# Image loads of the curvature-flow stage moved from the sync DMA queue to the gpsimd DMA queue

A Trainium2 kernel in raw Bass, reviewed for correctness before it was run.

## The reference

~~~python
import numpy as np
import jax
import jax.numpy as jnp
def _softmax(x, axis=-1):
    return jax.nn.softmax(x, axis=axis)
def _gelu(x):
    return jax.nn.gelu(x, approximate=True)
def _silu(x):
    return jax.nn.silu(x)
def _sigmoid(x):
    return jax.nn.sigmoid(x)
def _layernorm(x, axis=-1, eps=1e-5):
    m = jnp.mean(x, axis=axis, keepdims=True)
    v = jnp.var(x, axis=axis, keepdims=True)
    return (x - m) / jnp.sqrt(v + eps)
def _scatter_add(tgt, idx, src, axis=0):
    return tgt.at[idx].add(src)
def _segment_sum(src, seg, n):
    return jax.ops.segment_sum(src, seg, n)
kernel_name = 'mk_conv_seq_d2_conv_nchw16_79ad52'
def setup_inputs(seed: int = 0):
    np.random.seed(seed)
    _w = jnp.asarray
    def _rec_inputs():
        import jax
        import jax.numpy as jnp
        _gk = jax.random.key(seed)
        x = 0.0002103 + 1 * jax.random.normal(jax.random.fold_in(_gk, 1), (8, 16, 512, 512), jnp.float32)
        return x
    x = _rec_inputs()
    def _L0_conv_setup():
        import jax, jax.numpy as jnp
        import numpy as np
        SOBEL_X = jnp.array([[-1.0, 0.0, 1.0], [-2.0, 0.0, 2.0], [-1.0, 0.0, 1.0]], dtype=jnp.float32) / 8.0
        SOBEL_Y = jnp.array([[-1.0, -2.0, -1.0], [0.0, 0.0, 0.0], [1.0, 2.0, 1.0]], dtype=jnp.float32) / 8.0
        TIME_STEPS = 10
        DT = 0.01
        EPS = 1e-06
        def _dwconv(u, k2d):
            C = u.shape[1]
            k = jnp.broadcast_to(k2d[None, None], (C, 1, 3, 3))
            return jax.lax.conv_general_dilated(u, k, window_strides=(1, 1), padding=((1, 1), (1, 1)), dimension_numbers=('NCHW', 'OIHW', 'NCHW'), feature_group_count=C)
        def _derivs(u):
            ux = _dwconv(u, SOBEL_X)
            uy = _dwconv(u, SOBEL_Y)
            uxx = _dwconv(ux, SOBEL_X)
            uxy = _dwconv(ux, SOBEL_Y)
            uyy = _dwconv(uy, SOBEL_Y)
            c = lambda t: jnp.clip(t, -10.0, 10.0)
            return (c(ux), c(uy), c(uxx), c(uxy), c(uyy))
        key = jax.random.key(seed)
        x = jax.random.normal(key, (8, 16, 512, 512), dtype=jnp.float32)
        return {'x': x, 'alpha_param': jnp.float32(0.1), 'beta_param': jnp.float32(0.01)}
    _L0_conv_all = _L0_conv_setup()
    _L0_conv_in = {k: v for k, v in _L0_conv_all.items() if k in ('alpha_param', 'beta_param', )}
    del _L0_conv_all
    def _L1_conv_setup():
        import jax, jax.numpy as jnp
        import numpy as np
        def _conv2d_same(x, w, b):
            y = jax.lax.conv_general_dilated(x, w, window_strides=(1, 1), padding=((1, 1), (1, 1)), dimension_numbers=('NCHW', 'OIHW', 'NCHW'))
            return y + b[None, :, None, None]
        key = jax.random.key(seed)
        ks = jax.random.split(key, 5)
        B, C, H, W = (16, 16, 512, 512)
        K = 3
        bound = float(np.sqrt(1.0 / (C * K * K)))
        x = jax.random.normal(ks[0], (B, C, H, W), dtype=jnp.float32)
        w1 = jax.random.uniform(ks[1], (C, C, K, K), minval=-bound, maxval=bound, dtype=jnp.float32)
        b1 = jax.random.uniform(ks[2], (C,), minval=-bound, maxval=bound, dtype=jnp.float32)
        w2 = jax.random.uniform(ks[3], (C, C, K, K), minval=-bound, maxval=bound, dtype=jnp.float32)
        b2 = jax.random.uniform(ks[4], (C,), minval=-bound, maxval=bound, dtype=jnp.float32)
        return {'x': x, 'w1': w1, 'b1': b1, 'w2': w2, 'b2': b2}
    _L1_conv_all = _L1_conv_setup()
    _L1_conv_in = {k: v for k, v in _L1_conv_all.items() if k in ('w1', 'b1', 'w2', 'b2', )}
    del _L1_conv_all
    return {
        "x": x,
        "L0_conv_alpha_param": _L0_conv_in["alpha_param"],
        "L0_conv_beta_param": _L0_conv_in["beta_param"],
        "L1_conv_w1": _L1_conv_in["w1"],
        "L1_conv_b1": _L1_conv_in["b1"],
        "L1_conv_w2": _L1_conv_in["w2"],
        "L1_conv_b2": _L1_conv_in["b2"],
    }
def reference(x, L0_conv_alpha_param, L0_conv_beta_param, L1_conv_w1, L1_conv_b1, L1_conv_w2, L1_conv_b2):
    import jax
    import jax.numpy as jnp
    def _L0_conv_ref(x, alpha_param, beta_param):
        import jax, jax.numpy as jnp
        import numpy as np
        SOBEL_X = jnp.array([[-1.0, 0.0, 1.0], [-2.0, 0.0, 2.0], [-1.0, 0.0, 1.0]], dtype=jnp.float32) / 8.0
        SOBEL_Y = jnp.array([[-1.0, -2.0, -1.0], [0.0, 0.0, 0.0], [1.0, 2.0, 1.0]], dtype=jnp.float32) / 8.0
        TIME_STEPS = 10
        DT = 0.01
        EPS = 1e-06
        def _dwconv(u, k2d):
            C = u.shape[1]
            k = jnp.broadcast_to(k2d[None, None], (C, 1, 3, 3))
            return jax.lax.conv_general_dilated(u, k, window_strides=(1, 1), padding=((1, 1), (1, 1)), dimension_numbers=('NCHW', 'OIHW', 'NCHW'), feature_group_count=C)
        def _derivs(u):
            ux = _dwconv(u, SOBEL_X)
            uy = _dwconv(u, SOBEL_Y)
            uxx = _dwconv(ux, SOBEL_X)
            uxy = _dwconv(ux, SOBEL_Y)
            uyy = _dwconv(uy, SOBEL_Y)
            c = lambda t: jnp.clip(t, -10.0, 10.0)
            return (c(ux), c(uy), c(uxx), c(uxy), c(uyy))
        alpha = jnp.abs(alpha_param)
        beta = jnp.abs(beta_param)
        def step(u, _):
            ux, uy, uxx, uxy, uyy = _derivs(u)
            g2 = ux * ux + uy * uy
            denK = jnp.maximum(1.0 + g2, EPS)
            K = jnp.clip((uxx * uyy - uxy * uxy) / (denK * denK + EPS), -5.0, 5.0)
            denH = jnp.sqrt(1.0 + g2 + EPS)
            H = ((1.0 + uy * uy) * uxx - 2.0 * ux * uy * uxy + (1.0 + ux * ux) * uyy) / (2.0 * denH ** 3 + EPS)
            H = jnp.clip(H, -5.0, 5.0)
            diff = jnp.clip(alpha * K + beta * H, -1.0, 1.0)
            u = u + DT * diff
            u = jnp.pad(u[:, :, 1:-1, 1:-1], ((0, 0), (0, 0), (1, 1), (1, 1)), mode='edge')
            return (u, None)
        u, _ = jax.lax.scan(step, x, None, length=TIME_STEPS)
        return 0.7 * u + 0.3 * x
    def _L1_conv_ref(x, w1, b1, w2, b2):
        import jax, jax.numpy as jnp
        import numpy as np
        def _conv2d_same(x, w, b):
            y = jax.lax.conv_general_dilated(x, w, window_strides=(1, 1), padding=((1, 1), (1, 1)), dimension_numbers=('NCHW', 'OIHW', 'NCHW'))
            return y + b[None, :, None, None]
        out = _conv2d_same(x, w1, b1)
        out = jax.nn.relu(out)
        out = _conv2d_same(out, w2, b2)
        return out + x
    def _gn(v, G=8, eps=1e-5):
        B_, C_, H_, W_ = v.shape
        g = v.reshape(B_, G, C_ // G, H_, W_)
        m = jnp.mean(g, axis=(2, 3, 4), keepdims=True)
        s = jnp.var(g, axis=(2, 3, 4), keepdims=True)
        return ((g - m) / jnp.sqrt(s + eps)).reshape(v.shape)
    def _ln_c(v, eps=1e-6):
        m = jnp.mean(v, axis=1, keepdims=True)
        s = jnp.var(v, axis=1, keepdims=True)
        return (v - m) / jnp.sqrt(s + eps)
    def _ln_t(v, eps=1e-5):
        m = jnp.mean(v, axis=-1, keepdims=True)
        s = jnp.var(v, axis=-1, keepdims=True)
        return (v - m) / jnp.sqrt(s + eps)
    def _to_tokens(v):
        B_, C_, H_, W_ = v.shape
        return v.reshape(B_, C_, H_ * W_).transpose(0, 2, 1)
    def _from_tokens(t, like):
        B_, C_, H_, W_ = like.shape
        return t.transpose(0, 2, 1).reshape(B_, C_, H_, W_)
    x = _L0_conv_ref(x, L0_conv_alpha_param, L0_conv_beta_param)
    x = _L1_conv_ref(x, L1_conv_w1, L1_conv_b1, L1_conv_w2, L1_conv_b2)
    return x
_drawn_inputs = setup_inputs
def setup_inputs(seed=0):
    import zlib
    import numpy as np
    out = dict(_drawn_inputs(seed))
    spreads = {}
    factors = {'L1_conv_b1': 3.193}
    for name, (base, spread) in spreads.items():
        noise = np.random.default_rng([zlib.crc32(name.encode()), seed]).standard_normal(out[name].shape)
        drawn = base * np.exp(spread * noise) if base else spread * noise
        out[name] = jnp.asarray(drawn.astype(out[name].dtype))
    for name, factor in factors.items():
        out[name] = (out[name] * factor).astype(out[name].dtype)
    return out
~~~

## The kernel before

This version passed the check below.

Parts that the change does not touch are left out, as marked.

~~~python
import math
from contextlib import ExitStack
import concourse.bass as bass
from concourse import mybir
ALU = mybir.AluOpType
ACT = mybir.ActivationFunctionType
F32 = mybir.dt.float32
F32R = mybir.dt.float32r
P = 128
STEPS = 10
DT = 0.01
EPS = 1e-6
FIELD_CLIP = 10.0
CURVATURE_CLIP = 5.0
DIFF_CLIP = 1.0
KEEP, SKIP = 0.7, 0.3
PR, PC = 16, 8
PY, PX = 32, 64
COLS = PY * PX
WIDE = PX + 1
RUN = PY * WIDE
BEFORE = 1 + WIDE
SPLIT = BEFORE + RUN + BEFORE
SMOOTH, DIFF = [1, 2, 1], [-1, 0, 1]
# ... lines 25 to 30 left out
FIELDS = {
# ... lines 32 to 37 left out
ORDER = list(FIELDS)
# ... lines 39 to 48 left out
RING = ring_runs()
HALO = sum(n for _, _, n, _ in RING)
def stencil_matrices():
# ... lines 52 to 60 left out
    for f, name in enumerate(ORDER):
        down, across, divisor = FIELDS[name]
        reach = len(down) // 2
        for m, pixels in ((f, inside), (len(ORDER) + f, ring)):
            for k, (sr, sc) in enumerate(pixels):
                for o, (r, c) in enumerate(inside):
                    i, j = sr - r + reach, sc - c + reach
                    if 0 <= i < len(down) and 0 <= j < len(across):
                        out[k, m, o] = np.float32(down[i] * across[j] / divisor)
    for m, unit in ((-2, -1.0), (-1, 1.0)):
        out[:, m, :] = unit * np.eye(P, dtype=np.float32)
    return out
def curvature_flow(nc, keep, semaphores, x, alpha, beta, stencils, mixed, tame):
    B, _, C, _, _ = mixed.shape
    IMAGES = B * C
    SLOTS = 4
    CHUNKS = 2 * SLOTS
    ROUNDS = IMAGES // SLOTS
    HALF = COLS // 2
    BANK = 512
    ROWS = PY // 2
    BODY = 2 * CHUNKS
    MATRICES = 2 * len(ORDER)
    LAST_FIELD = "uxx"
    RINGS = 16 * len(RING)
    assert ROUNDS * SLOTS == IMAGES and C % SLOTS == 0
    with ExitStack() as ctx:
        path = "tame_" if tame else "any_"
        def sb(name, shape, dt=F32):
            return ctx.enter_context(nc.sbuf_tensor(path + name, shape, dt))
        def sem(name):
            if name not in semaphores:
                semaphores[name] = keep.enter_context(nc.semaphore(name))
            return semaphores[name]
        U = sb("U", [P, SLOTS, COLS])
        split = [sb(f"split{i}", [P, 2, SPLIT], F32R) for i in range(SLOTS)]
        halo = [sb(f"halo{j}", [HALO, 2, RUN], F32R) for j in range(2)]
        M = sb("M", [P, MATRICES, P], F32R)
        unit = sb("unit", [P, 2, P])
        stage = [sb(f"stage{j}", [P, COLS]) for j in range(2)]
        def pair(name):
            return [sb(f"{name}{j}", [P, HALF]) for j in range(2)]
        ux2, uy2, cross, uyy = pair("ux2"), pair("uy2"), pair("cross"), pair("uyy")
        slope = [sb(f"slope{j}", [P, 2, HALF]) for j in range(2)]
        uxy2 = sb("uxy2", [P, HALF])
        par = sb("par", [P, 4])
        a_raw, b_raw, a_dt, b_dt = (par[:, i:i + 1] for i in range(4))
        slot = [ctx.enter_context(nc.psum_tensor(f"{path}slot{i}", [P, HALF], F32)) for i in range(4)]
        ps = {"ux": slot[0], "uy": slot[1], "uyy": slot[0], "uxy": slot[1], "uxx": slot[2]}
        inverse = slot[3]
        params_in = sem("params_in")
        stencils_in = sem("stencils_in")
        stencils_rounded = sem("stencils_rounded")
        unit_in = sem("unit_in")
        zeroed = sem("zeroed")
        param_step = sem("param_step")
        x_in = [sem(f"x_in{k}") for k in range(CHUNKS)]
        stage_in = [sem(f"stage_in{j}") for j in range(2)]
        columns_done = [sem(f"columns_done{k}") for k in range(CHUNKS)]
        rows_done = [sem(f"rows_done{k}") for k in range(CHUNKS)]
        halo_in = [sem(f"halo_in{i}") for i in range(SLOTS)]
        stored = [sem(f"stored{j}") for j in range(2)]
        product = {n: sem(f"{n}_product") for n in ORDER}
        ready = {n: (product[n] if tame else sem(f"{n}_clipped")) for n in ORDER}
        ux_copied = sem("ux_copied")
        ux2_ready = sem("ux2_ready")
        uy2_ready = sem("uy2_ready")
        uyy_copied = sem("uyy_copied")
        uxy2_ready = sem("uxy2_ready")
        slope_ready = sem("slope_ready")
        slope2_ready = sem("slope2_ready")
        logs_ready = sem("logs_ready")
        power_ready = sem("power_ready")
        log_ready = sem("log_ready")
        inv_k_ready = sem("inv_k_ready")
        inv_h_ready = sem("inv_h_ready")
        cross_ready = sem("cross_ready")
        cross_term = sem("cross_term")
        uxx_term = sem("uxx_term")
        uyy_term = sem("uyy_term")
        prod_k = sem("prod_k")
        num_k_ready = sem("num_k_ready")
        sum_h = sem("sum_h")
        num_h_ready = sem("num_h_ready")
        k_ready = sem("k_ready")
        k_clipped = sem("k_clipped")
        h_ready = sem("h_ready")
        h_clipped = sem("h_clipped")
        k_added = sem("k_added")
        diff_sum = sem("diff_sum")
        diff_clipped = sem("diff_clipped")
        updated = sem("updated")
        hi_ready = sem("hi_ready")
        lo_ready = sem("lo_ready")
        scaled = sem("scaled")
        blended = sem("blended")
        stage_done, stage_free, split_whole = sem("stage_done"), sem("stage_free"), sem("split_whole")
        def half(c):
            return U[:, c % CHUNKS // 2, c % 2 * HALF:(c % 2 + 1) * HALF]
        def half_rows(c):
            return half(c).rearrange("p (y x) -> p y x", x=PX)
        def split_rows(c, part):
            inner = split[c % CHUNKS // 2][:, part, BEFORE:BEFORE + RUN].rearrange("p (y x) -> p y x", x=WIDE)
            return inner[:, c % 2 * ROWS:(c % 2 + 1) * ROWS, 0:PX]
        def halo_rows(c, part):
            rows = halo[c % 4 // 2][:, part, :].rearrange("p (y x) -> p y x", x=WIDE)
            return rows[:, c % 2 * ROWS:(c % 2 + 1) * ROWS, 0:PX]
        def staged(c):
            return stage[c % 4 // 2][:, c % 2 * HALF:(c % 2 + 1) * HALF]
        def done(t, c):
            return t + 2 * (c + 1)
        def split_done(t, c):
            return t + 2 * (c + 1) + BODY
        def exists(kind, c):
            return not (kind == "first" and c < 0) and not (kind == "tail" and c >= 0)
        def ends(kind, c):
            return (kind in ("closing", "last") and c >= 0) or (kind in ("opening", "tail") and c < 0)
        def goes_on(kind, c):
            return not (kind == "last" and c >= 0) and not (kind == "tail" and c < 0)
        def walk(eng, period):
            def body(t, kind, r=None):
                for k in range(CHUNKS):
                    period(t, k, kind, r)
            body(0, "first")
            with eng.Fori(BODY, (STEPS - 1) * BODY, BODY) as t:
                body(t, "middle")
            with eng.Fori(0, ROUNDS - 1) as r:
                body(r * (STEPS * BODY) + (STEPS - 1) * BODY, "closing", r)
                body(r * (STEPS * BODY) + STEPS * BODY, "opening", r)
                with eng.Fori((STEPS + 1) * BODY, (2 * STEPS - 1) * BODY, BODY) as t:
                    body(r * (STEPS * BODY) + t, "middle")
            body((ROUNDS * STEPS - 1) * BODY, "last", ROUNDS - 1)
            body(ROUNDS * STEPS * BODY, "tail", ROUNDS - 1)
        block = ctx.enter_context(nc.Block())
        @block.sync
        def _(sp):
            sp.dma_start(a_raw, alpha.partition_broadcast(P)).then_inc(params_in, 16)
            sp.dma_start(b_raw, beta.partition_broadcast(P)).then_inc(params_in, 16)
            sp.dma_start(stage[0][:, 0:MATRICES * P].rearrange("p (n m) -> p n m", m=P),
                         stencils[:, 0:MATRICES, :]).then_inc(stencils_in, 16)
            sp.dma_start(unit[:, :, :], stencils[:, MATRICES:, :]).then_inc(unit_in, 16)
            def load_half(r, k):
                sp.dma_start(half(k), x[bass.ds(r * SLOTS + k // 2, 1), :, k % 2 * HALF:(k % 2 + 1) * HALF].rearrange(
                    "o p c -> (o p) c")).then_inc(x_in[k], 16)
            def load_stage(r, i):
                sp.wait_ge(stored[i % 2], r * 32 + (i // 2 * 16 + 16))
                sp.sem_inc(stage_free, 1)
                sp.dma_start(stage[i % 2][:, :], x[bass.ds(r * SLOTS + i, 1), :, :].rearrange(
                    "o p c -> (o p) c")).then_inc(stage_in[i % 2], 16)
            def exchange(i, j):
                at = 0
                for first, step, n, shift in RING:
                    sp.dma_start(halo[j][at:at + n, :, :].bitcast(F32),
                                 split[i][first:first + (n - 1) * step + 1:step, :,
                                          BEFORE + shift:BEFORE + shift + RUN].bitcast(F32)).then_inc(halo_in[i], 16)
                    at += n
            def edge_columns(t, c):
                u = half_rows(c)
                sp.wait_ge(updated, done(t, c))
                signal = columns_done[c % CHUNKS]
                for edge, inner, px in ((0, 1, 0), (PC - 1, PC - 2, PX - 1)):
                    sp.dma_start(u[place(edge):P:PC, :, px:px + 1], u[place(inner):P:PC, :, px:px + 1],
                                 allow_slow_non_contiguous=True).then_inc(signal, 16)
            def edge_rows(t, c):
                u = half_rows(c)
                sp.wait_ge(columns_done[c % CHUNKS], t * 2 + (32 if c >= 0 else 0))
                signal = rows_done[c % CHUNKS]
                if c % 2 == 0:
                    sp.dma_start(u[0:PC, 0:1, :], u[PC:2 * PC, 0:1, :]).then_inc(signal, 16)
                else:
                    sp.dma_start(u[P - PC:P, ROWS - 1:ROWS, :], u[P - 2 * PC:P - PC, ROWS - 1:ROWS, :]).then_inc(signal, 16)
            def store(r, i):
                image = mixed[bass.ds(r // (C // SLOTS), 1), :, bass.ds(r % (C // SLOTS) * SLOTS + i, 1), :, :]
                sp.dma_start(image.rearrange("b r o g c -> (b r o) g c"), stage[i % 2][:, :]).then_inc(stored[i % 2], 16)
            def period(t, k, kind, r):
                closing = kind in ("closing", "last")
                c = k - 3
                if exists(kind, c) and ends(kind, c):
                    sp.wait_ge(blended, r * CHUNKS + (c % CHUNKS + 1))
                    sp.sem_inc(stage_done, 1)
                    if goes_on(kind, c):
                        load_half(r + 1, c % CHUNKS)
                for i, there in ((0, closing and k == 0), (1, closing and k == 1), (2, closing and k == 6),
                                 (3, kind in ("opening", "tail") and k == 0)):
                    if there:
                        load_stage(r, i)
                c = k - 2
                if exists(kind, c):
                    edge_columns(t, c)
                    edge_rows(t, c)
                if k % 2 == 0 and kind != "tail" and not (kind == "last" and k == CHUNKS - 2):
                    sp.wait_ge(lo_ready, split_done(t, k - 5))
                    sp.sem_inc(split_whole, 1)
                    if not (kind == "first" and k == 0):
                        sp.wait_ge(product[LAST_FIELD], done(t, k - 1))
                    exchange((k + 2) % CHUNKS // 2, (k + 2) % 4 // 2)
                c = k - 4
                if exists(kind, c) and ends(kind, c) and c % 2:
                    store(r, c % CHUNKS // 2)
            for k in range(CHUNKS):
                load_half(0, k)
            for j in range(2):
                sp.sem_inc(stored[j], 16)
            sp.wait_ge(stencils_rounded, 1)
            sp.wait_ge(lo_ready, 4)
            exchange(0, 0)
            walk(sp, period)
            for j in range(2):
                sp.wait_ge(stored[j], ROUNDS * 32 + 16)
        @block.gpsimd
        def _(pool):
            def low(t, c):
                pool.wait_ge(hi_ready, split_done(t, c))
                nc.gpsimd.tensor_tensor(split_rows(c, 1), half_rows(c), split_rows(c, 0).bitcast(F32),
                                        ALU.subtract).then_inc(lo_ready, 2)
            def second_terms(t, c):
                pool.wait_ge(uxx_term, done(t, c))
                pool.wait_ge(uyy_term, done(t, c))
                nc.gpsimd.tensor_tensor(ux2[c % 2][:, :], ux2[c % 2][:, :], uy2[c % 2][:, :],
                                        ALU.add).then_inc(sum_h, 2)
            def numerator_h(t, c):
                pool.wait_ge(cross_term, done(t, c))
                pool.wait_ge(sum_h, done(t, c))
                nc.gpsimd.tensor_tensor(ux2[c % 2][:, :], ux2[c % 2][:, :], cross[c % 2][:, :],
                                        ALU.add).then_inc(num_h_ready, 2)
            def period(t, k, kind, r):
                if exists(kind, k - 1):
                    second_terms(t, k - 1)
                    numerator_h(t, k - 1)
                if exists(kind, k - 3) and goes_on(kind, k - 3):
                    low(t, k - 3)
            for k in range(CHUNKS):
                low(0, k - CHUNKS)
            walk(pool, period)
        @block.scalar
        def _(act):
            act.preload_act_table_set("natural_log_exp_and_others")
            act.wait_ge(stencils_in, 16)
            nc.scalar.activation(M[:, :, :], stage[0][:, 0:MATRICES * P].rearrange("p (n m) -> p n m", m=P),
                                 ACT.Copy).then_inc(stencils_rounded, 1)
            act.wait_ge(zeroed, 1)
            def high(t, c):
                nc.scalar.activation(split_rows(c, 0), half_rows(c), ACT.Copy).then_inc(hi_ready, 2)
            def copy_ux(t, c, fresh):
                act.wait_ge(ready["ux"], done(t, c))
                if not fresh:
                    act.wait_ge(num_h_ready, done(t, c - 2))
                nc.scalar.activation(cross[c % 2][:, :], ps["ux"][:, :], ACT.Copy).then_inc(ux_copied, 2)
            def square_ux(t, c, fresh):
                if not fresh:
                    act.wait_ge(updated, done(t, c - 2))
                nc.scalar.activation(ux2[c % 2][:, :], ps["ux"][:, :], ACT.Square).then_inc(ux2_ready, 2)
            def square_uy(t, c, fresh):
                act.wait_ge(cross_ready, done(t, c))
                if not fresh:
                    act.wait_ge(sum_h, done(t, c - 2))
                nc.scalar.activation(uy2[c % 2][:, :], ps["uy"][:, :], ACT.Square).then_inc(uy2_ready, 2)
            def copy_uyy(t, c, fresh):
                act.wait_ge(ready["uyy"], done(t, c))
                if not fresh:
                    act.wait_ge(k_added, done(t, c - 2))
                nc.scalar.activation(uyy[c % 2][:, :], ps["uyy"][:, :], ACT.Copy).then_inc(uyy_copied, 2)
            def square_uxy(t, c, first):
                act.wait_ge(ready["uxy"], done(t, c))
                if not first:
                    act.wait_ge(num_k_ready, done(t, c - 1))
                nc.scalar.activation(uxy2[:, :], ps["uxy"][:, :], ACT.Square).then_inc(uxy2_ready, 2)
            def square_slope(t, c, fresh):
                act.wait_ge(slope_ready, done(t, c))
                if not fresh:
                    act.wait_ge(k_ready, done(t, c - 2))
                nc.scalar.activation(slope[c % 2][:, 1, :], slope[c % 2][:, 0, :], ACT.Square).then_inc(slope2_ready, 2)
            def logs(t, c):
                both = slope[c % 2][:, :, :]
                act.wait_ge(slope2_ready, done(t, c))
                nc.scalar.activation(both, both, ACT.Ln, bias=EPS).then_inc(logs_ready, 2)
            def inverse_k(t, c):
                s2 = slope[c % 2][:, 1, :]
                act.wait_ge(logs_ready, done(t, c))
                nc.scalar.activation(s2, s2, ACT.Exp, scale=-1.0).then_inc(inv_k_ready, 2)
            def power(t, c):
                s = slope[c % 2][:, 0, :]
                act.wait_ge(logs_ready, done(t, c))
                nc.scalar.activation(s, s, ACT.Exp, scale=1.5, bias=math.log(2.0)).then_inc(power_ready, 2)
            def log_power(t, c):
                s = slope[c % 2][:, 0, :]
                act.wait_ge(power_ready, done(t, c))
                nc.scalar.activation(s, s, ACT.Ln, bias=EPS).then_inc(log_ready, 2)
            def inverse_h(t, c, first):
                act.wait_ge(log_ready, done(t, c))
                if not first:
                    act.wait_ge(h_ready, done(t, c - 1))
                nc.scalar.activation(inverse[:, :], slope[c % 2][:, 0, :], ACT.Exp, scale=-1.0).then_inc(inv_h_ready, 2)
            def scale(r, c):
                i = c % CHUNKS // 2
                act.wait_ge(stage_in[i % 2], r * 32 + (i // 2 * 16 + 16))
                nc.scalar.mul(staged(c), staged(c), SKIP).then_inc(scaled, 1)
            def next_high(t, c, kind, r):
                if ends(kind, c):
                    act.wait_ge(x_in[c % CHUNKS], r * 16 + 32)
                else:
                    act.wait_ge(rows_done[c % CHUNKS], t + (16 if c >= 0 else 0))
                high(t, c)
            def period(t, k, kind, r):
                first = kind == "first" and k == 0
                fresh = kind == "first" and k < 2
                if exists(kind, k - 1):
                    power(t, k - 1)
                    log_power(t, k - 1)
                if exists(kind, k):
                    copy_ux(t, k, fresh)
                if exists(kind, k - 1):
                    inverse_k(t, k - 1)
                if exists(kind, k):
                    square_ux(t, k, fresh)
                    square_uy(t, k, fresh)
                if exists(kind, k - 1):
                    inverse_h(t, k - 1, kind == "first" and k == 1)
                if exists(kind, k):
                    square_slope(t, k, fresh)
                    copy_uyy(t, k, fresh)
                if exists(kind, k - 3) and goes_on(kind, k - 3):
                    next_high(t, k - 3, kind, r)
                if exists(kind, k):
                    square_uxy(t, k, first)
                    logs(t, k)
                if exists(kind, k - 2) and ends(kind, k - 2):
                    scale(r, k - 2)
            for k in range(CHUNKS):
                act.wait_ge(x_in[k], 16)
                high(0, k - CHUNKS)
            walk(act, period)
        @block.vector
        def _(dve):
            for i in range(SLOTS - 1):
                nc.vector.memset(split[i][:, :, :].bitcast(F32), 0.0)
            nc.vector.memset(split[SLOTS - 1][:, :, :].bitcast(F32), 0.0).then_inc(zeroed, 1)
            dve.wait_ge(params_in, 32)
            for raw, dt in ((a_raw, a_dt), (b_raw, b_dt)):
                nc.vector.tensor_scalar(dt, raw, -1.0, None, ALU.mult).then_inc(param_step, 1)
            dve.wait_ge(param_step, 2)
            for raw, dt in ((a_raw, a_dt), (b_raw, b_dt)):
                nc.vector.tensor_tensor(dt, raw, dt, ALU.max).then_inc(param_step, 1)
            dve.wait_ge(param_step, 4)
            for dt in (a_dt, b_dt):
                nc.vector.tensor_scalar(dt, dt, DT, None, ALU.mult).then_inc(param_step, 1)
            dve.wait_ge(param_step, 6)
            def stt(out, a, s, b, op0, op1):
                return nc.vector.scalar_tensor_tensor(out=out, in0=a, scalar=s, in1=b, op0=op0, op1=op1)
            def clip(name, t, c):
                if not tame:
                    dve.wait_ge(product[name], done(t, c))
                    nc.vector.tensor_scalar(ps[name][:, :], ps[name][:, :], FIELD_CLIP, -FIELD_CLIP, ALU.min,
                                            ALU.max).then_inc(ready[name], 2)
            def sum_squares(t, c, fresh):
                dve.wait_ge(ux2_ready, done(t, c))
                dve.wait_ge(uy2_ready, done(t, c))
# ... lines 418 to 444 left out
            def clip_k(t, c):
                K = uyy[c % 2][:, :]
# ... lines 447 to 456 left out
            def add_k(t, c):
                K = uyy[c % 2][:, :]
                dve.wait_ge(k_clipped, done(t, c))
                if tame:
                    stt(half(c), K, a_dt, half(c), ALU.mult, ALU.add).then_inc(k_added, 2)
                else:
                    nc.vector.tensor_scalar(K, K, a_dt, None, ALU.mult).then_inc(k_added, 2)
            def add_h(t, c):
# ... lines 465 to 467 left out
                if tame:
                    stt(half(c), Hh, b_dt, half(c), ALU.mult, ALU.add).then_inc(updated, 2)
                    return
                stt(Hh, Hh, b_dt, K, ALU.mult, ALU.add).then_inc(diff_sum, 2)
# ... lines 472 to 474 left out
                dve.wait_ge(diff_clipped, done(t, c))
                nc.vector.tensor_tensor(half(c), half(c), Hh, ALU.add).then_inc(updated, 2)
            def blend(t, c, r):
                dve.wait_ge(rows_done[c % CHUNKS], t + (16 if c >= 0 else 0))
                dve.wait_ge(scaled, r * CHUNKS + (c % CHUNKS + 1))
                stt(staged(c), half(c), KEEP, staged(c), ALU.mult, ALU.add).then_inc(blended, 1)
            def period(t, k, kind, r):
                if exists(kind, k - 3) and ends(kind, k - 3):
                    blend(t, k - 3, r)
                if exists(kind, k - 1):
                    term_uxx(t, k - 1)
                    term_uxy(t, k - 1)
                    determinant(t, k - 1)
                if exists(kind, k - 2):
                    add_h(t, k - 2)
                if exists(kind, k):
                    clip("ux", t, k)
                    clip("uy", t, k)
                    multiply_first(t, k)
                if exists(kind, k - 1):
                    curvature_k(t, k - 1)
                if exists(kind, k):
                    sum_squares(t, k, kind == "first" and k < 2)
                if exists(kind, k - 1):
                    curvature_h(t, k - 1)
                    clip_k(t, k - 1)
                    clip_h(t, k - 1)
                    add_k(t, k - 1)
                if exists(kind, k):
                    clip("uyy", t, k)
                    term_uyy(t, k)
# ... lines 506 to 509 left out
        def _(pe):
            pe.wait_ge(stencils_rounded, 1)
            pe.wait_ge(unit_in, 16)
            def derivative(name, c):
                f = ORDER.index(name)
                n = 0
                for matrix, lanes, rows in ((f, P, split_rows), (len(ORDER) + f, HALO, halo_rows)):
                    for part in range(2):
                        for b in range(2):
                            y = BANK // PX
                            last = nc.tensor.matmul(ps[name][:, b * BANK:(b + 1) * BANK], M[0:lanes, matrix, :],
                                                    rows(c, part)[:, b * y:(b + 1) * y, :],
                                                    start=(n < 2), stop=(n >= 6))
                            n += 1
                last.then_inc(product[name], 2)
            def subtract_square(t, c):
                pe.wait_ge(prod_k, done(t, c))
                pe.wait_ge(uxy2_ready, done(t, c))
                for b in range(2):
                    last = nc.tensor.matmul(ps["uxx"][:, b * BANK:(b + 1) * BANK], unit[:, 0, :],
                                            uxy2[:, b * BANK:(b + 1) * BANK], start=False, stop=True, skip_group_check=True)
                last.then_inc(num_k_ready, 2)
            def period(t, k, kind, r):
                first = kind == "first" and k == 0
                if exists(kind, k):
                    if k % 2 == 0:
                        pe.wait_ge(halo_in[k // 2], t * len(RING) + RINGS)
# ... lines 537 to 541 left out
                    derivative("uy", k)
                if exists(kind, k - 1):
                    subtract_square(t, k - 1)
                if exists(kind, k):
                    pe.wait_ge(ux2_ready, done(t, k))
                    derivative("uyy", k)
# ... lines 548 to 553 left out
def residual_convolutions(nc, mixed, w1, b1, w2, b2, out):
    B, C = out.shape[:2]
    H, W = PY * PR, PX * PC
    K = 3
    IN = P // C
    OLD = K - 1
    NEW = IN - OLD
    UNITS = (H + 1 + NEW - 1) // NEW
    OLD_P, NEW_P = OLD * C, NEW * C
    LAST_HIDDEN = H - NEW * (UNITS - 1)
    LAST = LAST_HIDDEN + 1
    PW = W + 2 * PX
    HALF = W // 2
    BUFS = 6
    assert IN * C == P and OLD_P == 32 and UNITS % 2 == 0 and BUFS % 2 == 0
    assert (UNITS - 2) % BUFS == 0 and 0 < LAST_HIDDEN < NEW
    def rows_of(u):
        first, last = max(u * NEW - 1, 0), min(u * NEW - 1 + IN, H)
        cuts = [first] + [y for y in range(first + 1, last) if y % PR == 0] + [last]
        return [((a - (u * NEW - 1)) * C, a, b - a) for a, b in zip(cuts, cuts[1:])]
    def loads_before(u):
        return sum(len(rows_of(w)) for w in range((u - 1) % BUFS + 1, u + 1, BUFS))
    EACH_BATCH = [loads_before(UNITS - 1 - BUFS + j) for j in range(BUFS)]
    with ExitStack() as ctx:
        def sb(name, shape, dt=F32):
            return ctx.enter_context(nc.sbuf_tensor(name, shape, dt))
        def sem(name):
            return ctx.enter_context(nc.semaphore(name))
# ... lines 582 to 589 left out
        ph = [ctx.enter_context(nc.psum_tensor(f"ph{j}", [P, W], F32)) for j in range(2)]
        po = [ctx.enter_context(nc.psum_tensor(f"po{j}", [P, W], F32)) for j in range(2)]
# ... lines 592 to 595 left out
        masks = sem("masks")
        x_in = [sem(f"x_in_{j}") for j in range(BUFS)]
        x_top_in, x_bottom_in = sem("x_top_in"), sem("x_bottom_in")
        x_wrapped = sem("x_wrapped")
# ... lines 600 to 605 left out
        WEIGHT_DMAS = 2 * NEW * (K + 1)
# ... lines 607 to 611 left out
        def _(sp):
# ... lines 613 to 621 left out
            for j in range(2):
                sp.sem_inc(out_stored[j], 16)
            def load(b, u):
                signal = x_top_in if u == 0 else x_bottom_in if u == UNITS - 1 else x_in[(u - 1) % BUFS]
                for p0, y, n in rows_of(u):
                    rows = mixed[bass.ds(b, 1), y % PR:y % PR + n, :, :, y // PR * PX:(y // PR + 1) * PX]
                    sp.dma_start(source(u)[p0:p0 + n * C, PX:PX + W],
                                 rows.rearrange("b r c g x -> (b r c) g x")).then_inc(signal, 16)
            def store(b, u):
                sp.wait_ge(out_ready, count(b, u) + 2)
                skip = 1 if u == 0 else 0
                rows = (LAST if u == UNITS - 1 else NEW) - skip
                dst = out[bass.ds(b, 1), :, u * NEW - 1 + skip:u * NEW - 1 + skip + rows, :]
                sp.dma_start(dst.rearrange("b c r w -> r (b c) w"), res[u % 2][skip * C:(skip + rows) * C, :]).then_inc(
                    out_stored[u % 2], 16)
# ... lines 637 to 648 left out
        def _(act):
            act.wait_ge(masks, 1)
            act.sem_inc(hidden_ready, 2)
            act.sem_inc(new_hidden, 6)
            def hidden(b, u):
                v, j = count(b, u), u % 2
# ... lines 655 to 657 left out
                act.wait_ge(hidden_ready, v + 1)
                for dst, cols in ((PX, slice(0, W)), (1, slice(HALF - PX, HALF - 1)),
                                  (PX + W, slice(HALF + 1, HALF + PX))):
                    nc.scalar.activation(hid[j][:, dst:dst + cols.stop - cols.start], ph[j][:, cols], ACT.Relu,
                                         bias=bias1_bottom if bottom else bias1,
                                         scale=keep_bottom if bottom else 1.0).then_inc(new_hidden, 1)
                act.wait_ge(new_hidden, v * 3 + 6)
                if u == 0:
                    act.sem_inc(hidden_ready, 1)
                else:
                    nc.scalar.activation(hid[j][0:OLD_P, 1:PW - 1], hid[1 - j][NEW_P:P, 1:PW - 1],
# ... lines 669 to 673 left out
        def _(dve):
# ... lines 675 to 685 left out
            nc.vector.tensor_tensor(bias1_bottom, bias1, keep_bottom, ALU.mult).then_inc(masks, 1)
            dve.sem_inc(out_ready, 2)
            def wrap(b, u):
                t, n = source(u), len(rows_of(u)) * 16
# ... lines 690 to 693 left out
                else:
                    j = (u - 1) % BUFS
                    dve.wait_ge(x_in[j], b * (16 * EACH_BATCH[j]) + 16 * loads_before(u))
                nc.vector.tensor_copy(t[:, 1:PX], t[:, HALF:HALF + PX - 1])
                nc.vector.tensor_copy(t[:, PX + W:PX + W + PX - 1], t[:, PX + HALF + 1:PX + HALF + PX]).then_inc(
                    x_wrapped, 1)
            def residual(b, u):
# ... lines 701 to 715 left out
        def _(pe):
            pe.wait_ge(masks, 1)
            pe.sem_inc(out_product, 2)
            def product(out_ps, weights, cols, src):
                nc.tensor.matmul(out_ps, weights[:, 1, 0:cols], src[:, PX:PX + W], start=True, stop=False)
                for dx, half, at in ((0, 0, PX + HALF), (0, 1, 0), (2, 0, 2 * PX + HALF), (2, 1, PX)):
                    last = nc.tensor.matmul(out_ps[:, half * HALF:(half + 1) * HALF], weights[:, dx, 0:cols],
                                            src[:, at:at + HALF], start=False, stop=(dx == 2 and half == 1))
                return last
            def hidden(b, u):
                pe.wait_ge(x_wrapped, count(b, u))
# ... lines 727 to 740 left out
def input_is_tame(nc, x, alpha, beta, verdict):
    N = x.shape[0]
    TILE = 16384
    TILES = P * COLS // TILE
    BOUND = FIELD_CLIP - 2 * STEPS * DT
    SUM_BOUND = (1 - 1e-6) * DIFF_CLIP / CURVATURE_CLIP
    xs = x.rearrange("n p c -> n (p c)")
    assert TILES % 2 == 0
    with ExitStack() as ctx:
        tile = [ctx.enter_context(nc.sbuf_tensor(f"scan{j}", [N, TILE], F32)) for j in range(2)]
        tops = ctx.enter_context(nc.sbuf_tensor("tops", [N, 3], F32))
        most = ctx.enter_context(nc.sbuf_tensor("most", [N, 1], F32))
        par = ctx.enter_context(nc.sbuf_tensor("scan_par", [1, 4], F32))
        loaded = [ctx.enter_context(nc.semaphore(f"scan_in{j}")) for j in range(2)]
        params_in = ctx.enter_context(nc.semaphore("scan_params_in"))
        scanned = ctx.enter_context(nc.semaphore("scanned"))
        step = ctx.enter_context(nc.semaphore("scan_step"))
        reduced = ctx.enter_context(nc.semaphore("reduced"))
        tile_scanned = ctx.enter_context(nc.semaphore("tile_scanned"))
        block = ctx.enter_context(nc.Block())
        @block.sync
        def _(sp):
            sp.dma_start(par[:, 0:1], alpha).then_inc(params_in, 16)
            sp.dma_start(par[:, 1:2], beta).then_inc(params_in, 16)
            with sp.Fori(0, TILES // 2) as i:
                for j in range(2):
                    t = i * 2
                    sp.wait_ge(scanned, t + (j + 1))
                    sp.dma_start(tile[j][:, :], xs[:, bass.ds((t + j) * TILE, TILE)]).then_inc(loaded[j], 16)
        @block.vector
        def _(dve):
# ... lines 772 to 776 left out
            link(nc.vector.memset(tops[:, :], 0.0))
            dve.sem_inc(scanned, 2)
            with dve.Fori(0, TILES // 2) as i:
                for j in range(2):
# ... lines 781 to 795 left out
        @block.gpsimd
        def _(pool):
            pool.wait_ge(scanned, TILES + 2)
            nc.gpsimd.partition_all_reduce(most[:, :], tops[:, 0:1], N, bass.bass_isa.ReduceOp.max).then_inc(
                reduced, 1)
def program(nc, x, alpha, beta, stencils, w1, b1, w2, b2, mixed, out):
    with nc.sbuf_tensor("verdict", [1, 1], mybir.dt.int32) as verdict:
# ... lines 803 to 811 left out
def kernel(x, L0_conv_alpha_param, L0_conv_beta_param, L1_conv_w1, L1_conv_b1, L1_conv_w2, L1_conv_b2):
# ... lines 813 to 815 left out
    B, C, H, W = x.shape
# ... lines 817 to 831 left out
    ins = [nc.dram_tensor(k, v.shape, mybir.dt.from_np(v.dtype), kind="ExternalInput").ap() for k, v in arrays.items()]
    mixed = nc.dram_tensor("mixed", (B, PR, C, PC, COLS), F32, kind="Internal").ap()
    out = nc.dram_tensor("out", (B, C, H, W), F32, kind="ExternalOutput").ap()
# ... lines 835 to 839 left out
~~~

## The change

The sync queue issues every load, edge copy, halo exchange and store of the curvature flow. The change gives the loads of `x` into `U` and into `stage` to gpsimd, so that they no longer sit in line with the latency-bound edge and halo copies. The waits that guard those loads (`blended` before `load_half`, `stored` before `load_stage`) move along with them. Sync keeps the stencil loads, edge columns, edge rows, exchanges and stores.

~~~diff
--- before.py
+++ after.py
@@ -198,16 +198,8 @@
             sp.dma_start(b_raw, beta.partition_broadcast(P)).then_inc(params_in, 16)
             sp.dma_start(stage[0][:, 0:MATRICES * P].rearrange("p (n m) -> p n m", m=P),
                          stencils[:, 0:MATRICES, :]).then_inc(stencils_in, 16)
             sp.dma_start(unit[:, :, :], stencils[:, MATRICES:, :]).then_inc(unit_in, 16)
-            def load_half(r, k):
-                sp.dma_start(half(k), x[bass.ds(r * SLOTS + k // 2, 1), :, k % 2 * HALF:(k % 2 + 1) * HALF].rearrange(
-                    "o p c -> (o p) c")).then_inc(x_in[k], 16)
-            def load_stage(r, i):
-                sp.wait_ge(stored[i % 2], r * 32 + (i // 2 * 16 + 16))
-                sp.sem_inc(stage_free, 1)
-                sp.dma_start(stage[i % 2][:, :], x[bass.ds(r * SLOTS + i, 1), :, :].rearrange(
-                    "o p c -> (o p) c")).then_inc(stage_in[i % 2], 16)
             def exchange(i, j):
                 at = 0
                 for first, step, n, shift in RING:
                     sp.dma_start(halo[j][at:at + n, :, :].bitcast(F32),
@@ -232,19 +224,8 @@
             def store(r, i):
                 image = mixed[bass.ds(r // (C // SLOTS), 1), :, bass.ds(r % (C // SLOTS) * SLOTS + i, 1), :, :]
                 sp.dma_start(image.rearrange("b r o g c -> (b r o) g c"), stage[i % 2][:, :]).then_inc(stored[i % 2], 16)
             def period(t, k, kind, r):
-                closing = kind in ("closing", "last")
-                c = k - 3
-                if exists(kind, c) and ends(kind, c):
-                    sp.wait_ge(blended, r * CHUNKS + (c % CHUNKS + 1))
-                    sp.sem_inc(stage_done, 1)
-                    if goes_on(kind, c):
-                        load_half(r + 1, c % CHUNKS)
-                for i, there in ((0, closing and k == 0), (1, closing and k == 1), (2, closing and k == 6),
-                                 (3, kind in ("opening", "tail") and k == 0)):
-                    if there:
-                        load_stage(r, i)
                 c = k - 2
                 if exists(kind, c):
                     edge_columns(t, c)
                     edge_rows(t, c)
@@ -256,10 +237,8 @@
                     exchange((k + 2) % CHUNKS // 2, (k + 2) % 4 // 2)
                 c = k - 4
                 if exists(kind, c) and ends(kind, c) and c % 2:
                     store(r, c % CHUNKS // 2)
-            for k in range(CHUNKS):
-                load_half(0, k)
             for j in range(2):
                 sp.sem_inc(stored[j], 16)
             sp.wait_ge(stencils_rounded, 1)
             sp.wait_ge(lo_ready, 4)
@@ -268,8 +247,16 @@
             for j in range(2):
                 sp.wait_ge(stored[j], ROUNDS * 32 + 16)
         @block.gpsimd
         def _(pool):
+            def load_half(r, k):
+                pool.dma_start(half(k), x[bass.ds(r * SLOTS + k // 2, 1), :, k % 2 * HALF:(k % 2 + 1) * HALF].rearrange(
+                    "o p c -> (o p) c")).then_inc(x_in[k], 16)
+            def load_stage(r, i):
+                pool.wait_ge(stored[i % 2], r * 32 + (i // 2 * 16 + 16))
+                pool.sem_inc(stage_free, 1)
+                pool.dma_start(stage[i % 2][:, :], x[bass.ds(r * SLOTS + i, 1), :, :].rearrange(
+                    "o p c -> (o p) c")).then_inc(stage_in[i % 2], 16)
             def low(t, c):
                 pool.wait_ge(hi_ready, split_done(t, c))
                 nc.gpsimd.tensor_tensor(split_rows(c, 1), half_rows(c), split_rows(c, 0).bitcast(F32),
                                         ALU.subtract).then_inc(lo_ready, 2)
@@ -283,13 +270,26 @@
                 pool.wait_ge(sum_h, done(t, c))
                 nc.gpsimd.tensor_tensor(ux2[c % 2][:, :], ux2[c % 2][:, :], cross[c % 2][:, :],
                                         ALU.add).then_inc(num_h_ready, 2)
             def period(t, k, kind, r):
+                closing = kind in ("closing", "last")
+                c = k - 3
+                if exists(kind, c) and ends(kind, c):
+                    pool.wait_ge(blended, r * CHUNKS + (c % CHUNKS + 1))
+                    pool.sem_inc(stage_done, 1)
+                    if goes_on(kind, c):
+                        load_half(r + 1, c % CHUNKS)
+                for i, there in ((0, closing and k == 0), (1, closing and k == 1), (2, closing and k == 6),
+                                 (3, kind in ("opening", "tail") and k == 0)):
+                    if there:
+                        load_stage(r, i)
                 if exists(kind, k - 1):
                     second_terms(t, k - 1)
                     numerator_h(t, k - 1)
                 if exists(kind, k - 3) and goes_on(kind, k - 3):
                     low(t, k - 3)
+            for k in range(CHUNKS):
+                load_half(0, k)
             for k in range(CHUNKS):
                 low(0, k - CHUNKS)
             walk(pool, period)
         @block.scalar
~~~

## The check

The check is the build for the chip, then a run in the instruction-level simulator with its race detector on. The run must end, and the outputs must be finite and agree with the reference within bounds. The ways it can end:

A. it passes
B. a data race: two accesses to the same memory (SBUF, PSUM or DRAM) that nothing orders, a PSUM bank conflict among them
C. a semaphore race: a wait that different increments can meet, or an increment or clear that is not ordered with a wait and can change what the wait sees
D. deadlock or hang: instructions wait on each other for ever, whether the build finds the cycle, the simulator stops, or the run times out
E. NaN or inf turns up in an output or on the way
F. wrong values: finite, but they differ from the reference by more than the check allows
G. a read of memory that was never written or still holds another tile's data, or an access out of bounds
H. the build refuses the kernel: no space, an operand or instruction that the hardware rules do not allow, or a check of the builder such as low-precision accumulation
I. the chip stops the program with an error

## The review, before the run

**Least trusted place: sync's `store`, which has no wait of its own.** Before, sync's `period` ran `sp.wait_ge(blended, r * CHUNKS + (c % CHUNKS + 1))` for `c = k - 3`. One period later it issued the store for `c = k - 4`. That wait guarded `load_half` and, without saying so, the store as well. It now runs only on gpsimd. The remaining order has to come from other sync waits.

In most periods it does. Sync's period k runs `edge_columns(t, k - 2)`, which waits for `updated`. Vector's period k runs `blend(k - 3)` before `add_h(k - 2)`, and `blend(k - 4)` ran one period earlier. Vector finishes in order, and the code already relies on that: only the last `split` memset increments `zeroed`. So `updated` for k-2 covers the blend.
- closing or last, k=5 and 7: waits for updated(3) and updated(5). Ordered.
- opening, k=1 and 3: waits for updated(-1) and updated(1). Ordered.
- tail, k=1: updated(-1) comes after blend(-2) and blend(-3). Image 2 is ordered.
- tail, k=3: `exists("tail", 1)` is false, so `edge_columns` is skipped. At k=2, c=0 is skipped too. `exchange` is skipped for the whole tail.

At tail k=3 the last vector progress sync has seen is updated(-1), from tail k=1. With ROUNDS = 32 that is `updated >= 5120`. blend(-1) runs in vector's tail k=2, after that `add_h`. It also waits for `rows_done[7]`, which comes from the row DMA that sync issued at k=1. Sync waits for `columns_done`, issues the row copy, stores image 2, and then stores image 3 at once from `stage[1]`. Meanwhile vector has still to write `staged(-1)`, the second half of `stage[1]`. ScalarE's scale(-1) on the same bytes is not ordered with that store either. Previously sync waited for blended >= 31*8+8 = 256 here. Now a DMA read and a vector write of the same SBUF bytes are unordered. Without a detector, half of the last image would probably go out before its blend.

**Checked and found sound**
- `load_half(r+1, c)` overwriting `U`: gpsimd waits for `blended`, and the blend waited for `rows_done`. ScalarE waits for `x_in`, and `low` waits for `hi_ready` after that.
- `load_stage` reusing `stage`: it waits for `stored[i % 2]` at r*32+16 or r*32+32. The counts are one initial 16 plus two stores per round per buffer, and the final wait of 32*32+16 matches.
- `stage[0]` as stencil staging: sync used to wait for `stencils_rounded` before loading over it. gpsimd gets the same order from `hi_ready`, whose ScalarE increments follow the copy into `M`.
- Semaphore steps: store 3 follows the completion of store 1 through load, scale, blend(-2) and updated(-1). `x_in[k]` gets one DMA per round, and ScalarE's waits match.
- Deadlock, closing k=6: `load_stage(2)` needs store 0 from sync's k=5, which needs updated(3). That needs gpsimd work no later than period 4.
- Deadlock, opening k=0: `load_stage(3)` needs store 1 from closing k=7, which needs updated(5) and gpsimd period 6. No cycle.
- Deadlock, `blended`: the blend opens vector's period and needs only the previous period's edge rows and scale. gpsimd waiting for it before `second_terms` closes no loop.
- Hardware rules: the moved DMAs are plain fp32 copies from DRAM to SBUF over 128 partitions. There is no transpose or PSUM, so the gpsimd queue may carry them. Descriptor generation sharing VectorE's port costs time only.
- Numerics, PSUM banks and shapes are untouched.

Both the tame and the clipped path contain this tail, so whichever one the verdict selects reaches it. The detector should name the `stage[1]` conflict before outputs are compared.

Chances: A 4%, B 88%, C 2%, D 2%, E 0%, F 2%, G 0%, H 2%, I 0%.

Forecast: B

## The result

The version failed with a data race.

~~~text
RaceCondition: Single-core race (core 0)
READ(tame_stage1) without proper synchronization with prior op WRITE(tame_stage1) which is Activation instruction #30977, but this READ is only synchronized with Activation instructions through #30976. The current op is SDMA packets on HWDGE queue of SP (qSPDynamicHW) engines 0,1,2,3,4,5,6,7,8,9,10,11,12,13,14,15 (#18069 on engine 0).
Prior Instruction I-3073 : ACT Activation wait:S[stage_in1]>=1024 out=[dt.float32@tame_stage1_set+1024:[[2048, 128], [1, 1024]]] in=[dt.float32@tame_stage1_set+1024:[[2048, 128], [1, 1024]], 0, 0.3, 0] func=ActivationFunctionType.Identity  update:S[scaled]++1
Current Instruction I-829 :  SP DMACopy out=[dt.float32@mixed_set+29605888:[[262144, 16], [2048, 8], [1, 2048]]] in=[dt.float32@tame_stage1_set:[[2048, 128], [1, 1], [1, 2048]]] queue=qSPDynamicHW mode=Copy oob_is_err=True cce_op=AluOpType.bypass single_packet=False ant_dge_precooked=False  update:S[stored1]+=16
Prior Instruction Traceback:
  File 
~~~

## The repair

A later version passed the same check. Against the failing version:

~~~diff
--- before.py
+++ after.py
@@ -148,19 +148,19 @@
         h_clipped = sem("h_clipped")
         k_added = sem("k_added")
         diff_sum = sem("diff_sum")
         diff_clipped = sem("diff_clipped")
         updated = sem("updated")
         hi_ready = sem("hi_ready")
         lo_ready = sem("lo_ready")
         scaled = sem("scaled")
         blended = sem("blended")
-        stage_done, stage_free, split_whole = sem("stage_done"), sem("stage_free"), sem("split_whole")
+        image_done, stage_done, stage_free, split_whole = sem("image_done"), sem("stage_done"), sem("stage_free"), sem("split_whole")
         def half(c):
             return U[:, c % CHUNKS // 2, c % 2 * HALF:(c % 2 + 1) * HALF]
         def half_rows(c):
             return half(c).rearrange("p (y x) -> p y x", x=PX)
         def split_rows(c, part):
             inner = split[c % CHUNKS // 2][:, part, BEFORE:BEFORE + RUN].rearrange("p (y x) -> p y x", x=WIDE)
             return inner[:, c % 2 * ROWS:(c % 2 + 1) * ROWS, 0:PX]
         def halo_rows(c, part):
             rows = halo[c % 4 // 2][:, part, :].rearrange("p (y x) -> p y x", x=WIDE)
@@ -231,18 +231,20 @@
                     edge_rows(t, c)
                 if k % 2 == 0 and kind != "tail" and not (kind == "last" and k == CHUNKS - 2):
                     sp.wait_ge(lo_ready, split_done(t, k - 5))
                     sp.sem_inc(split_whole, 1)
                     if not (kind == "first" and k == 0):
                         sp.wait_ge(product[LAST_FIELD], done(t, k - 1))
                     exchange((k + 2) % CHUNKS // 2, (k + 2) % 4 // 2)
                 c = k - 4
                 if exists(kind, c) and ends(kind, c) and c % 2:
+                    sp.wait_ge(blended, r * CHUNKS + (c % CHUNKS + 1))
+                    sp.sem_inc(image_done, 1)
                     store(r, c % CHUNKS // 2)
             for j in range(2):
                 sp.sem_inc(stored[j], 16)
             sp.wait_ge(stencils_rounded, 1)
             sp.wait_ge(lo_ready, 4)
             exchange(0, 0)
             walk(sp, period)
             for j in range(2):
                 sp.wait_ge(stored[j], ROUNDS * 32 + 16)
~~~

## Which parts matter

Each of these was run through the same check:

- only the part of the repair at lines 157 to 157 (from `stage_done, stage_free, split_whole = sem("stage_done"), sem("stage_fr`) of the failing version: failed with a data race, as before

## Why

**What was lost.** In the passing version sync's `period` ran `sp.wait_ge(blended, r * CHUNKS + (c % CHUNKS + 1))` for `c = k - 3`. One period later it issued `store(r, c % CHUNKS // 2)` for `c = k - 4`. The wait was written beside `load_half`, but it also kept each store behind the blend of its image. The change moved the wait to gpsimd. `store` has no wait of its own, and gpsimd's wait for the last blend is not carried back to sync by any semaphore.

**Why most stores stayed ordered.** Sync still runs `edge_columns(t, k - 2)`, which waits for `updated`. Vector runs `blend` for k-3 before `add_h` for k-2 in one period, so `updated` implies the needed blends. In the tail this stops: `exists("tail", c)` is false for c >= 0, so periods 2 and 3 have no `edge_columns`, and `exchange` is skipped for the whole tail.

**The order of events in the tail.**
- Sync, k=1: waits for `updated` >= 5120 (t = 32*10*16, c = -1). It issues the edge copies and stores image 2.
- Sync, k=2: issues nothing.
- Sync, k=3: c = -1, stores image 3 from `stage[1]`.
- ScalarE, k=0 runs `scale` for c = -2, and at k=1 for c = -1. Nothing lies between them.
- Vector, k=1 blends c = -2, then runs `add_h` for c = -1. At k=2 it blends c = -1.

Through `updated`, sync knows that blend(-2) ran, and blend(-2) waited for `scaled` from scale(-2). Of scale(-1) and blend(-1) it knows nothing.

**The message fits this.** `wait:S[stage_in1]>=1024` is 31*32 + (16+16), that is r = 31 and image 3. The offset `+1024` is the second half, c = -1. The destination offset 29605888 is 7*4194304 + 15*16384: batch 7, channel 15, the last image.

Counted from the code, ScalarE's activations on one path are:
- 1 copy into `M`;
- 2560 `high`;
- 11 per half over 2560 half-steps, 28160;
- 256 `scale`.

The sum is 30977, so #30977 is the last one, scale(-1). #30976 is then scale(-2), exactly as far as the tool says sync is ordered.

**The repair.** The line that orders the store is `sp.wait_ge(blended, r * CHUNKS + (c % CHUNKS + 1))` placed ahead of `store`, with the `image_done` increment between them. For the last image it asks for 31*8+8 = 256. blend(-1) supplies that increment and itself waited for `scaled` at 256. So the one wait puts the store behind the vector write and, through it, behind the ScalarE write. It is a real ordering, and it no longer depends on what edge work happens to precede the store.

The declaration of `image_done` was run alone and failed as before, as it must: it only names a semaphore. Nothing in the repaired version waits on `image_done`, so `sp.sem_inc(image_done, 1)` orders nothing. Whether the builder needs that increment after the wait is not settled. The wait without it was not run.

**Not settled.** The tool reported the ScalarE write. The vector write by blend(-1) is unordered by the same code, but no message shows it. The clipped path contains the same tail; only `tame_stage1` is named.

## On a chip

Yes, it could: sync would issue the last store with no wait for scale(-1) or blend(-1), so half of the last image could go out unscaled or unblended, depending on timing. The Trainium skill's architecture overview calls unsynchronised access by independent engines to the same memory a real hazard, and its DMA page says that DMA engines do not wait on semaphores themselves. No chip run is shown, so how often it would strike is open.

## The review in hindsight

The review had the fault and the letter. What decided it was asking what the removed `blended` wait had also protected, then walking every store period by period: "In most periods it does", followed by "tail, k=3: `exists("tail", 1)` is false, so `edge_columns` is skipped." Stopping at the steady-state periods would have closed the suspicion wrongly, because the incidental order through `updated` holds for all stores but the last.

It built its case on the vector write and added that "ScalarE's scale(-1) on the same bytes is not ordered with that store either." The tool named that second write. Both come from the one missing wait, so the account stands. Its figures of 5120 for `updated` and 256 for `blended` agree with the code.

## What to carry to other kernels

When a wait moves to another engine along with the instruction beside it, list every later instruction on the old engine that relied on it, and give each one that is no longer ordered its own wait. Order that comes by way of other work must be checked in the first and last trips, where that work may be skipped. Here only the very last store lost its cover. In the repair, a wait on the issuing engine ahead of the DMA that needs it removes the dependence on that other work.
